# A change to a kernel

A Trainium2 kernel in raw Bass. Each change is traced through the code before it is run; then its result is given, and at the end why.

## The inputs

From the reference program:

~~~python
kernel_name = 'mk_adaln_d1_jaxref_r2_1c199f'
~~~

The reference program's inputs, by name, type and shape:

~~~text
L0_attn_x: float32 [1, 8192, 512]
L0_attn_Wq: float32 [1024, 512]
L0_attn_Wk: float32 [1024, 512]
L0_attn_Wv: float32 [1024, 512]
L0_attn_Wo: float32 [512, 1024]
L0_attn_Wg: float32 [1024, 512]
L0_attn_Wog: float32 [1024, 512]
L0_attn_Wd: float32 [16, 512]
L0_attn_bd: float32 [16]
L0_attn_norm_w: float32 [1024]
L0_ffn_W_r: float32 [512, 512]
L0_ffn_W_k: float32 [512, 512]
L0_ffn_W_v: float32 [512, 512]
L0_ffn_mu_r: float32 [512]
L0_ffn_mu_k: float32 [512]
L0_c: float32 [1, 512]
L0_wmod: float32 [512, 3072]
~~~

## The kernel

This version passes the check below. Parts that the changes do not touch are left out, as marked.

~~~python
from contextlib import ExitStack
import concourse.bass as bass
from concourse import mybir
F32 = mybir.dt.float32
F32R = mybir.dt.float32r
BF16 = mybir.dt.bfloat16
ALU = mybir.AluOpType
ACT = mybir.ActivationFunctionType
P = 128
DM = 512
HID = 1024
H = 16
DH = HID // H
TOK = 8192
CH = 128
NC = 2
T = NC * CH
NT = TOK // T
KD = DM // P
NP = HID // P
LN_EPS = 1e-5
RMS_EPS = 1.1920928955078125e-07
SA, CA, GA, SB, CB, GB = range(6)
def hold(eng, sem, value):
    if isinstance(value, int) and value <= 0:
        return
    eng.wait_ge(sem, value)
def signals(nc, ctx, prefix, names):
    return {n: ctx.enter_context(nc.semaphore(f"{prefix}_{n}")) for n in names.split()}
def three_passes(nc, out, w_hi, w_lo, x_hi, x_lo, first, last):
    nc.tensor.matmul(out, w_hi, x_hi, start=first, stop=False)
    nc.tensor.matmul(out, w_hi, x_lo, start=False, stop=False)
    return nc.tensor.matmul(out, w_lo, x_hi, start=False, stop=last)
def norm_parts(nc, ctx, name, sets):
    n = {"s": signals(nc, ctx, name, "x stats mv var_eps rstd xn")}
    for part, shape in (("x", [P, NC, DM]), ("stats", [P, sets, NC, 6]), ("mv", [P, sets, NC, 2]),
                        ("var_eps", [P, sets, NC]), ("rstd", [P, sets, NC])):
        n[part] = ctx.enter_context(nc.sbuf_tensor(f"{name}_norm_{part}", shape, F32))
    return n
def prepare(nc, t, jobs, name, norm, x_first, first=None):
    NS, NB = 4, 4
    is_mod = [len(job) == 2 for job in jobs]
    scales = [not m and job[1] is not None for m, job in zip(is_mod, jobs)]
    before = lambda flags, n: sum(flags[:n])
    banks_before = lambda n: 4 * (n - before(is_mod, n))
    with ExitStack() as ctx:
        stage = [ctx.enter_context(nc.sbuf_tensor(f"{name}_stage{n}", [P, 4, 512], F32)) for n in range(NS)]
        scaled = ctx.enter_context(nc.sbuf_tensor(f"{name}_scaled", [P, 4, 512], F32))
        sign = ctx.enter_context(nc.sbuf_tensor(f"{name}_sign", [P, 4, KD], F32))
        sums = ctx.enter_context(nc.sbuf_tensor(f"{name}_sums", [P, 2, 512], F32))
        bank = [ctx.enter_context(nc.psum_tensor(f"{name}_ps{n}", [P, 512], F32)) for n in range(NB)]
        mod_ps = [ctx.enter_context(nc.psum_tensor(f"{name}_mod{n}", [P, 512], F32)) for n in range(2)]
        s = signals(nc, ctx, name, "turned hi lo scaled read sum mod_out gate step "
                    "small filled masks exp one silu wd wd_hi mu")
        loaded = [ctx.enter_context(nc.semaphore(f"{name}_loaded{n}")) for n in range(NS)]
        if first:
            NV = 2 * KD + NP
            wd_rows = ctx.enter_context(nc.sbuf_tensor("wd_rows", [H, DM], F32))
            vec_rows = ctx.enter_context(nc.sbuf_tensor("vec_rows", [NV, P], F32))
            c_col = ctx.enter_context(nc.sbuf_tensor("c_col", [P, KD], F32))
            silu = ctx.enter_context(nc.sbuf_tensor("silu", [P, 3, KD], F32))
            wd_ps = ctx.enter_context(nc.psum_tensor("wd_ps", [P, 512], F32))
        block = ctx.enter_context(nc.Block())
        @block.sync
        def _(sp):
            for n, job in enumerate(jobs):
                if n >= NS:
                    m = n - NS
                    if scales[m]:
                        sp.wait_ge(s["scaled"], before(scales, m + 1))
                    else:
                        sp.wait_ge(s["read"], m + 1)
                sp.dma_start(stage[n % NS][:, :, :], job[0]).then_inc(loaded[n % NS], 16)
                if n == 1:
                    sp.dma_start(norm["x"][:, :, :], x_first).then_inc(norm["s"]["x"], 16)
                if n == 0 and first:
                    sp.dma_start(c_col[:, :], first["c"].rearrange("a (p t) -> (a p) t", t=KD)).then_inc(s["small"], 16)
                    sp.dma_start(wd_rows[:, :], first["wd"]).then_inc(s["small"], 16)
                    for vec, r0, rows in (("mu_r", 0, KD), ("mu_k", KD, KD), ("norm_w", 2 * KD, NP)):
                        sp.dma_start(vec_rows[r0:r0 + rows, :],
                                     first[vec].rearrange("(t p) -> t p", p=P)).then_inc(s["small"], 16)
                    sp.dma_start(t["bd"][:, :], first["bd"].rearrange("(h a) -> h a", a=1)).then_inc(s["small"], 16)
        @block.tensor
        def _(pe):
            if first:
                pe.wait_ge(s["masks"], 1)
            for n, job in enumerate(jobs):
                if is_mod[n]:
                    m = before(is_mod, n)
                    pe.wait_ge(s["sum"], KD * (m + 1))
                    hold(pe, s["mod_out"], m - 1)
                    for b in range(KD):
                        last = nc.tensor.matmul(mod_ps[m % 2][:, b:b + 1], sums[:, m % 2, b * P:(b + 1) * P],
                                                t["ones"][:, 0:1], start=True, stop=True)
                    last.then_inc(s["read"], 1)
                    continue
                if scales[n]:
                    pe.wait_ge(s["scaled"], before(scales, n + 1))
                else:
                    pe.wait_ge(loaded[n % NS], 16 * (n // NS + 1))
                src = scaled if scales[n] else stage[n % NS]
                for k in range(4):
                    m = banks_before(n) + k
                    hold(pe, s["lo"], m - NB + 1)
                    for r in range(4):
                        last = nc.tensor.transpose(bank[m % NB][:, r * P:(r + 1) * P], src[:, r, k * P:(k + 1) * P],
                                                   t["ident"][:, :])
                    if k < 3:
                        last.then_inc(s["turned"], 1)
                last.then_inc(s["read"], 1)
                if n == 1 and first:
                    pe.wait_ge(s["small"], 16 * 6)
                    for k in range(KD):
                        nc.tensor.transpose(wd_ps[:, k * H:(k + 1) * H], wd_rows[:, k * P:(k + 1) * P],
                                            t["ident"][0:H, 0:H])
                    nc.tensor.transpose(wd_ps[:, KD * H:KD * H + NV], vec_rows[:, :],
                                        t["ident"][0:NV, 0:NV]).then_inc(s["wd"], 1)
        def bank_ready(eng, n, k):
            if k < 3:
                eng.wait_ge(s["turned"], 3 * (n - before(is_mod, n)) + k + 1)
            else:
                eng.wait_ge(s["read"], n + 1)
        @block.gpsimd
        def _(pool):
            if first:
                pool.wait_ge(s["filled"], 1)
                one = t["ones"][:, :]
                nc.gpsimd.affine_select(out=t["ident"][:, :], in_=one, compare_op=ALU.is_equal, fill=0.0, base=0,
                                        pattern=[[-1, P]], channel_multiplier=1)
                nc.gpsimd.affine_select(out=t["upto"][:, :], in_=one, compare_op=ALU.is_ge, fill=0.0, base=0,
                                        pattern=[[1, P]], channel_multiplier=-1)
                nc.gpsimd.affine_select(out=t["after"][:, :], in_=one, compare_op=ALU.is_gt, fill=0.0, base=0,
                                        pattern=[[-1, P]], channel_multiplier=1).then_inc(s["masks"], 1)
            pool.wait_ge(norm["s"]["var_eps"], 1)
            nc.gpsimd.tensor_tensor(norm["rstd"][:, 0, :], norm["var_eps"][:, 0, :], t["minus_half"][:, 0:NC],
                                    ALU.pow).then_inc(norm["s"]["rstd"], 1)
            for n, job in enumerate(jobs):
                if scales[n]:
                    if before(scales, n) == 0:
                        pool.wait_ge(s["gate"], sum(1 for m, q in zip(is_mod, jobs) if m and q[1] in (GA, GB)))
                    pool.wait_ge(loaded[n % NS], 16 * (n // NS + 1))
                    earlier = [m for m in range(n) if scales[m]]
                    if earlier:
                        pool.wait_ge(s["read"], earlier[-1] + 1)
                    for r in range(4):
                        last = nc.gpsimd.tensor_scalar(scaled[:, r, :], stage[n % NS][:, r, :], job[1][:, r:r + 1],
                                                       1.0, ALU.mult, ALU.mult)
                    last.then_inc(s["scaled"], 1)
        @block.scalar
        def _(act):
            if first:
                nc.scalar.preload_act_table_set("natural_log_exp_and_others")
                act.wait_ge(s["small"], 16 * 6)
                nc.scalar.activation(silu[:, 0, :], c_col[:, :], ACT.Exp, scale=-1.0).then_inc(s["exp"], 1)
            for n, job in enumerate(jobs):
                if is_mod[n]:
                    continue
                for k, (hi, _, col_scale) in enumerate(job[2]):
                    m = banks_before(n) + k
                    bank_ready(act, n, k)
                    if col_scale is None:
                        nc.scalar.copy(hi, bank[m % NB][:, :]).then_inc(s["hi"], 1)
                    else:
                        nc.scalar.activation(hi, bank[m % NB][:, :], ACT.Copy, scale=col_scale).then_inc(s["hi"], 1)
        @block.vector
        def _(dve):
            if first:
                nc.vector.memset(t["ones"][:, :], 1.0).then_inc(s["filled"], 1)
                nc.vector.memset(t["minus_half"][:, :], -0.5)
                nc.vector.memset(t["zeros"][:, :], 0.0)
                dve.wait_ge(s["exp"], 1)
                nc.vector.tensor_scalar(silu[:, 1, :], silu[:, 0, :], 1.0, None, ALU.add).then_inc(s["one"], 1)
                dve.wait_ge(s["one"], 1)
                nc.vector.reciprocal(silu[:, 2, :], silu[:, 1, :]).then_inc(s["one"], 1)
                dve.wait_ge(s["one"], 2)
                nc.vector.tensor_tensor(t["silu_c"][:, :], c_col[:, :], silu[:, 2, :], ALU.mult).then_inc(s["silu"], 1)
                dve.wait_ge(s["masks"], 1)
                nc.vector.tensor_copy(t["after_r"][:, :], t["after"][:, :])
            def finish_mod(n):
                v, m = jobs[n][1], before(is_mod, n)
                gates = sum(1 for mod, job in zip(is_mod[:n], jobs) if mod and job[1] in (GA, GB))
                dve.wait_ge(s["read"], n + 1)
                nc.vector.tensor_copy(t["mod"][:, v, :], mod_ps[m % 2][:, 0:KD]).then_inc(s["mod_out"], 1)
                dve.wait_ge(s["mod_out"], m + 1)
                g = t["mod"][:, v, :]
                if v in (CA, CB):
                    nc.vector.tensor_scalar(t["ca1" if v == CA else "cb1"][:, :], g, 1.0, None, ALU.add)
                if v in (GA, GB):
                    nc.vector.tensor_scalar(sign[:, 0, :], g, 0.0, 2.0, ALU.is_ge, ALU.mult)
                    nc.vector.scalar_tensor_tensor(out=sign[:, 1, :], in0=g, scalar=-1.0, in1=g, op0=ALU.mult,
                                                   op1=ALU.max).then_inc(s["step"], 1)
                    dve.wait_ge(s["step"], 2 * gates + 1)
                    nc.vector.tensor_scalar(sign[:, 2, :], sign[:, 1, :], 0.25, None, ALU.max)
                    nc.vector.tensor_scalar(sign[:, 3, :], sign[:, 0, :], -1.0, None, ALU.add).then_inc(s["step"], 1)
                    dve.wait_ge(s["step"], 2 * gates + 2)
                    nc.vector.tensor_tensor(t["ga" if v == GA else "gb"][:, :], sign[:, 2, :], sign[:, 3, :],
                                            ALU.mult).then_inc(s["gate"], 1)
                    dve.wait_ge(s["gate"], gates + 1)
            unfinished = None
            for n, job in enumerate(jobs):
                if n == 2:
                    dve.wait_ge(norm["s"]["x"], 16)
                    for c in range(NC):
                        last = nc.vector.bn_stats(norm["stats"][:, 0, c, :], norm["x"][:, c, :])
                    last.then_inc(norm["s"]["stats"], 1)
                    dve.wait_ge(norm["s"]["stats"], 1)
# ... lines 207 to 209 left out
                    dve.wait_ge(norm["s"]["mv"], 1)
                    nc.vector.tensor_scalar(norm["var_eps"][:, 0, :], norm["mv"][:, 0, :, 1], LN_EPS, None,
                                            ALU.add).then_inc(norm["s"]["var_eps"], 1)
                if n == 4:
# ... lines 214 to 218 left out
                if is_mod[n]:
                    m = before(is_mod, n)
                    dve.wait_ge(loaded[n % NS], 16 * (n // NS + 1))
                    for k in range(KD):
                        rows, weight = stage[n % NS][:, k, :], t["silu_c"][:, k:k + 1]
                        if k == 0:
                            if first:
                                dve.wait_ge(s["silu"], 1)
                            nc.vector.tensor_scalar(sums[:, m % 2, :], rows, weight, None, ALU.mult).then_inc(s["sum"], 1)
                        else:
                            dve.wait_ge(s["sum"], KD * m + k)
                            nc.vector.scalar_tensor_tensor(out=sums[:, m % 2, :], in0=rows, scalar=weight, in1=sums[:, m % 2, :],
                                                           op0=ALU.mult, op1=ALU.add).then_inc(s["sum"], 1)
                    if unfinished is not None:
                        finish_mod(unfinished)
                    unfinished = n
                    continue
                if unfinished is not None:
                    finish_mod(unfinished)
                    unfinished = None
                for k, (hi, lo, col_scale) in enumerate(job[2]):
                    m = banks_before(n) + k
                    dve.wait_ge(s["hi"], m + 1)
                    if col_scale is None:
                        nc.vector.tensor_tensor(lo, bank[m % NB][:, :], hi.bitcast(F32),
                                                ALU.subtract).then_inc(s["lo"], 1)
# ... lines 245 to 260 left out
KINDS = "gqk"
USES = [(kind, b) for b in range(4) for kind in KINDS] + [("v", 0), ("v", 1)]
USES += [(kind, b) for b in range(4, NP) for kind in KINDS] + [("v", 2), ("v", 3)]
BY_ACT = [u for u in USES if u[0] != "k"]
NU, NA = len(USES), len(BY_ACT)
def attention_pass(nc, t, W, norm, x_v, o_v):
    with ExitStack() as ctx:
        def sb(name, shape, dt=F32):
            return ctx.enter_context(nc.sbuf_tensor(name, shape, dt))
        def ps(name, shape):
            return ctx.enter_context(nc.psum_tensor(name, shape, F32))
# ... lines 272 to 312 left out
        store = [ctx.enter_context(nc.semaphore(f"a_store{n}")) for n in range(2)]
        block = ctx.enter_context(nc.Block())
        def evacuated(eng, i, u):
            if u < 0:
                i, u = i - 1, u + NU
                if isinstance(i, int) and i < 0:
                    return
            kind, b = USES[u]
            if kind == "k":
                hold(eng, s["k"], NP * i + b + 1)
            else:
                hold(eng, s["by_act"], NA * i + BY_ACT.index(USES[u]) + 1)
        def proj_done(i, use):
            return NU * i + USES.index(use) + 1
        def act_done(i, use):
            return NA * i + BY_ACT.index(use) + 1
        def sp_tile(sp, i, gla, proj, prep):
            j = i - 1
            if prep:
                hold(sp, s["xT"], KD * (i + 1))
                sp.dma_start(x[:, :, :], x_v[i + 1]).then_inc(s["x"], 16)
            if gla:
                for p in range(NP):
                    sp.wait_ge(s["o"], NP * j + p + 1)
                    sp.dma_start(o_v[j, :, :, p * P:(p + 1) * P], o[:, p % 2, :, :]).then_inc(store[p % 2], 16)
        @block.sync
        def _(sp):
            sp_tile(sp, 0, False, True, True)
            sp_tile(sp, 1, True, True, True)
            with sp.Fori(2, NT - 1) as i:
                sp_tile(sp, i, True, True, True)
            sp_tile(sp, NT - 1, True, True, False)
            sp_tile(sp, NT, True, False, False)
            for n in range(2):
                sp.wait_ge(store[n], 16 * NP // 2 * NT)
# ... lines 348 to 363 left out
        def turn_x(pe, n):
            pe.wait_ge(s["xn"], NC * (n + 1))
            hold(pe, s["hT"], KD * n)
            hold(pe, s["w_new"], n)
            for k in range(KD):
                for c in range(NC):
                    last = nc.tensor.transpose(psT[:, k, c * CH:(c + 1) * CH], x[:, c, k * P:(k + 1) * P],
                                               t["ident"][:, :])
                last.then_inc(s["xT"], 1)
        def pe_tile(pe, i, gla, proj, prep):
            j = i - 1
            for p in range(NP):
                n = NP * j + p
                if gla:
# ... lines 378 to 385 left out
                    for c in range(NC):
                        cols = slice(c * CH, (c + 1) * CH)
                        last = three_passes(nc, psS[:, 2 * c:2 * c + 2, :], k_hi[:, cols], k_lo[:, cols],
                                            q_hi[:, c, :, :], q_lo[:, c, :, :], True, True)
                    last.then_inc(s["score"], 1)
# ... lines 391 to 449 left out
        def _(pe):
            turn_x(pe, 0)
            pe_tile(pe, 0, False, True, True)
            pe_tile(pe, 1, True, True, True)
            with pe.Fori(2, NT - 1) as i:
                pe_tile(pe, i, True, True, True)
            pe_tile(pe, NT - 1, True, True, False)
            pe_tile(pe, NT, True, False, False)
        def affine_h(act, n):
            hold(act, s["h_lo"], KD * n)
            for k in range(KD):
                act.wait_ge(s["xT"], KD * n + 2 * (k // 2) + 2)
                nc.scalar.activation(hT[:, k, :], psT[:, k, :], ACT.Identity, bias=t["mod"][:, SA, k:k + 1],
                                     scale=t["ca1"][:, k:k + 1]).then_inc(s["hT"], 1)
        def round_h(act, i):
            act.wait_ge(s["hT"], KD * (i + 1))
            hold(act, s["proj"], NU * i)
            for k in range(KD):
                nc.scalar.copy(h_hi[:, k, :], hT[:, k, :]).then_inc(s["h_hi"], 1)
        def copy_v(act, i, b):
            c, half = b % 2, b // 2
            act.wait_ge(s["proj"], proj_done(i, ("v", b)))
            hold(act, s["gla"], NP * (i - 1) + 4 * (half + 1))
            nc.scalar.copy(v[:, c, half * 512:(half + 1) * 512],
                           psJ[USES.index(("v", b)) % 2][:, :]).then_inc(s["by_act"], 1)
        def copy_qg(act, i, b):
            act.wait_ge(s["proj"], proj_done(i, ("g", b)))
            hold(act, s["gate2"], NP * i + b)
            nc.scalar.activation(gate[:, 0, :], psJ[USES.index(("g", b)) % 2][:, 0:T], ACT.Exp,
                                 scale=-1.0).then_inc(s["by_act"], 1)
            act.wait_ge(s["proj"], proj_done(i, ("q", b)))
            hold(act, s["gla"], NP * (i - 1) + b + 1)
            nc.scalar.copy(q[:, b, :], psJ[USES.index(("q", b)) % 2][:, 0:T]).then_inc(s["by_act"], 1)
        def round_pair(act, i, p):
            n = NP * i + p
            hold(act, s["k"], n + 1)
            act.wait_ge(s["by_act"], act_done(i, ("q", p)))
            hold(act, s["score"], n)
            nc.scalar.copy(k_hi[:, :], kg[:, p, :])
            for h in range(2):
                r = slice(h * DH, (h + 1) * DH)
                last = nc.scalar.copy(q_hi[r, :, h, :], q[r, p, :].rearrange("p (c t) -> p c t", c=NC))
            last.then_inc(s["kq_hi"], 1)
# ... lines 493 to 532 left out
        def _(act):
            affine_h(act, 0)
            act.wait_ge(s["zero"], 1)
            act_tile(act, 0, False, True, True)
            act_tile(act, 1, True, True, True)
            with act.Fori(2, NT - 1) as i:
                act_tile(act, i, True, True, True)
            act_tile(act, NT - 1, True, True, False)
            act_tile(act, NT, True, False, False)
        def norm_stats(dve, n):
            dve.wait_ge(s["x"], 16 * (n + 1))
            for c in range(NC):
                last = nc.vector.bn_stats(stats[:, c, :], x[:, c, :])
            last.then_inc(s["stats"], 1)
            dve.wait_ge(s["stats"], n + 1)
            nc.vector.memset(tick[:, 0:1], 0.0)
            for c in range(NC):
                last = nc.vector.bn_aggr(mv[:, c, :], stats[:, c, :])
            last.then_inc(s["mv"], 1)
            dve.wait_ge(s["mv"], n + 1)
            nc.vector.tensor_scalar(var_eps[:, :], mv[:, :, 1], LN_EPS, None, ALU.add).then_inc(s["var_eps"], 1)
        def norm_x(dve, n):
            dve.wait_ge(s["rstd"], n + 1)
            for c in range(NC):
                nc.vector.tensor_scalar(x[:, c, :], x[:, c, :], mv[:, c, 0:1], rstd[:, c:c + 1], ALU.subtract,
                                        ALU.mult).then_inc(s["xn"], 1)
        def rest_h(dve, i, k):
            dve.wait_ge(s["h_hi"], KD * i + k + 1)
            nc.vector.tensor_tensor(h_lo[:, k, :], hT[:, k, :], h_hi[:, k, :].bitcast(F32),
                                    ALU.subtract).then_inc(s["h_lo"], 1)
        def gate_start(dve, i, b):
            dve.wait_ge(s["by_act"], act_done(i, ("g", b)))
            nc.vector.tensor_scalar(gate[:, 1, :], gate[:, 0, :], 1.0, None, ALU.add).then_inc(s["gate1"], 1)
            dve.wait_ge(s["gate1"], NP * i + b + 1)
            nc.vector.reciprocal(gate[:, 2, :], gate[:, 1, :]).then_inc(s["gate2"], 1)
        def gate_end(dve, i, b):
            dve.wait_ge(s["gate2"], NP * i + b + 1)
            dve.wait_ge(s["proj"], proj_done(i, ("k", b)))
            hold(dve, s["gla"], NP * (i - 1) + b + 1)
            nc.vector.tensor_tensor(kg[:, b, :], psJ[USES.index(("k", b)) % 2][:, 0:T], gate[:, 2, :],
                                    ALU.mult).then_inc(s["k"], 1)
        def rest_q(dve, i, p):
            dve.wait_ge(s["kq_hi"], NP * i + p + 1)
            for h in range(2):
                r = slice(h * DH, (h + 1) * DH)
                last = nc.vector.tensor_tensor(q_lo[r, :, h, :], q[r, p, :].rearrange("p (c t) -> p c t", c=NC),
                                               q_hi[r, :, h, :].bitcast(F32), ALU.subtract)
            last.then_inc(s["q_lo"], 1)
        def dve_tile(dve, i, gla, proj, prep):
            j = i - 1
            for p in range(NP):
# ... lines 584 to 624 left out
                if p == 2 and proj:
                    dve.wait_ge(s["z"], i + 1)
                    nc.vector.tensor_scalar(zt[:, 0, :], psZ, t["bd"][:, 0:1], None, ALU.add).then_inc(s["zb"], 1)
                    dve.wait_ge(s["zb"], i + 1)
                    nc.vector.scalar_tensor_tensor(out=zt[:, 1, :], in0=zt[:, 0, :], scalar=-1.0, in1=zt[:, 0, :],
                                                   op0=ALU.mult, op1=ALU.min).then_inc(s["softin"], 1)
                if p == 3 and proj:
# ... lines 632 to 634 left out
                    dve.wait_ge(s["soft"], i + 1)
                    nc.vector.tensor_scalar(zt[:, 4, :], zt[:, 1, :], -1.0, None, ALU.mult).then_inc(s["gT"], 1)
                if p == 5 and proj:
                    dve.wait_ge(s["g_turned"], i + 1)
# ... lines 639 to 675 left out
        def _(dve):
            nc.vector.memset(state[:, :, :], 0.0)
            nc.vector.memset(mid[:, :], 0.0)
            nc.vector.memset(q_lo[:, :, :, :].bitcast(F32), 0.0)
            nc.vector.memset(q_hi[:, :, :, :].bitcast(F32), 0.0).then_inc(s["zero"], 1)
            dve.wait_ge(s["zero"], 1)
            dve_tile(dve, 0, False, True, True)
            dve_tile(dve, 1, True, True, True)
            with dve.Fori(2, NT - 1) as i:
                dve_tile(dve, i, True, True, True)
            dve_tile(dve, NT - 1, True, True, False)
            dve_tile(dve, NT, True, False, False)
        def rsqrt(pool, n):
            pool.wait_ge(s["var_eps"], n + 1)
            nc.gpsimd.tensor_tensor(rstd[:, :], var_eps[:, :], t["minus_half"][:, 0:NC], ALU.pow).then_inc(s["rstd"], 1)
        def spread_g(pool, i, p):
            if p == 0:
                pool.wait_ge(s["g"], i + 1)
            hold(pool, s["a"], NP * i + p)
            for dst, g in ((r_hi, g_hi), (r_lo, g_lo)):
                gg = g[:, :].bitcast(F32).rearrange("p (c h) -> p c h", c=NC)[:, :, 2 * p:2 * p + 2]
                last = nc.gpsimd.tensor_tensor(dst[:, :, :, :], gg.unsqueeze(3).to_broadcast([P, NC, 2, CH]),
                                               t["upto"][:, :].unsqueeze(1).unsqueeze(1).to_broadcast([P, NC, 2, CH]),
                                               ALU.mult)
            last.then_inc(s["r"], 1)
        def rest_k(pool, i, p):
            pool.wait_ge(s["kq_hi"], NP * i + p + 1)
            nc.gpsimd.tensor_tensor(k_lo[:, :], kg[:, p, :], k_hi[:, :].bitcast(F32), ALU.subtract).then_inc(s["k_lo"], 1)
# ... lines 704 to 724 left out
        def _(pool):
            pool_tile(pool, 0, False, True, True)
            pool_tile(pool, 1, True, True, True)
            with pool.Fori(2, NT - 1) as i:
                pool_tile(pool, i, True, True, True)
            pool_tile(pool, NT - 1, True, True, False)
            pool_tile(pool, NT, True, False, False)
def output_pass(nc, t, W, norm, x_v, o_v, out_v):
    with ExitStack() as ctx:
        def sb(name, shape, dt=F32):
            return ctx.enter_context(nc.sbuf_tensor(name, shape, dt))
        def ps(name, shape):
            return ctx.enter_context(nc.psum_tensor(name, shape, F32))
# ... lines 738 to 741 left out
        o = sb("o_rows", [P, NC, HID])
        og = sb("og", [P, 2, 512])
        z_hi = sb("z_hi", [P, NP, T], F32R)
        z_lo = sb("z_lo", [P, NP, T], F32R)
# ... lines 746 to 765 left out
        psK = psW + psG
        s = signals(nc, ctx, "b", "xb ol xT hT h_hi h_lo og sg sq ve3 rstd3 z tz zh zl wo x1 "
                 "st2 mv2 ve2 rstd2 xn2 xT2 h2 prev mixr xr_hi xr prevk mixk xk_hi xk last rr rs kt relu k2 ka_hi ka "
                 "kv fin1 fin keep store zero")
        s.update({"xa": norm["s"]["x"], "st1": norm["s"]["stats"], "mv1": norm["s"]["mv"],
# ... lines 771 to 788 left out
        def _(sp):
            sp.dma_start(o[:, :, :], o_v[0]).then_inc(s["ol"], 16)
            sp_tile(sp, 0, True, False, True)
            sp_tile(sp, 1, True, True, True)
            with sp.Fori(2, NT - 1) as i:
                sp_tile(sp, i, True, True, True)
            sp_tile(sp, NT - 1, True, True, False)
            sp_tile(sp, NT, False, True, False)
            sp.wait_ge(s["store"], 16 * NC * NT)
        def turn(pe, src, sem):
            for k in range(KD):
                for c in range(NC):
                    last = nc.tensor.transpose(psT[:, k, c * CH:(c + 1) * CH], src[:, c, k * P:(k + 1) * P],
                                               t["ident"][:, :])
                last.then_inc(sem, 1)
        def rows_product(bank, a_hi, a_lo, w, c, half, blocks, ready=()):
            for k in range(blocks):
                for at, eng, sem, value in ready:
                    if at == k:
                        eng.wait_ge(sem, value)
                ah, al = (a[:, k, c * CH:(c + 1) * CH] for a in (a_hi, a_lo))
                wh, wl = (a[:, k, half * 512:(half + 1) * 512] for a in w)
                last = three_passes(nc, bank[:, :], ah, al, wh, wl, k == 0, k == blocks - 1)
            return last
        def pe_tile(pe, i, att, ffn, prep):
            j = i - 1
            def turn_z(n):
                c, half = n // 2, n % 2
                pe.wait_ge(s["z"], 4 * i + n + 1)
                if n < 2:
                    pe.wait_ge(s["sg"], 4 * i + 3 + n)
                if n == 2:
                    hold(pe, s["fin1"], NC * j)
                for b in range(4):
                    last = nc.tensor.transpose(psZ[n][:, b * CH:(b + 1) * CH],
                                               o[:, c, (4 * half + b) * P:(4 * half + b + 1) * P], t["ident"][:, :])
                last.then_inc(s["tz"], 1)
            if att:
                pe.wait_ge(s["h_lo"], i + 1)
                for n in range(4):
                    if n < 2:
                        hold(pe, s["relu"], KD * (i - 1))
                    else:
                        pe.wait_ge(s["sg"], 4 * i + n - 1)
                    rows_product(psG[n % 2], h_hi, h_lo, W["og"], n // 2, n % 2, KD).then_inc(s["og"], 1)
            if att:
                turn_z(0)
# ... lines 836 to 858 left out
            if ffn:
# ... lines 860 to 862 left out
                for n in range(KD):
                    for k in range(KD):
                        wh, wl = (a[:, k, n * P:(n + 1) * P] for a in W["k2"])
                        last = three_passes(nc, psK[n][:, 0:T], wh, wl, xk_hi[:, k, :], xk_lo[:, k, :], k == 0,
                                            k == KD - 1)
                    last.then_inc(s["kt"], 1)
                pe.wait_ge(s["rs"], NC * (j + 1))
                for c in range(NC):
                    ready = [(k, pe, s["ka"], KD * j + k + 1) for k in range(KD)]
                    rows_product(psR[c], ra_hi, ra_lo, W["v2"], c, 0, KD, ready if c == 0 else ()).then_inc(s["kv"], 1)
        @block.tensor
        def _(pe):
            pe.wait_ge(s["xn"], NC)
            turn(pe, xn, s["xT"])
            pe_tile(pe, 0, True, False, True)
            pe_tile(pe, 1, True, True, True)
            with pe.Fori(2, NT - 1) as i:
                pe_tile(pe, i, True, True, True)
            pe_tile(pe, NT - 1, True, True, False)
            pe_tile(pe, NT, False, True, False)
        def affine_h(act, n, blocks):
            hold(act, s["h_lo"], n)
            for k in blocks:
                act.wait_ge(s["xT"], KD * n + 2 * (k // 2) + 2)
                nc.scalar.activation(hT[:, k, :], psT[:, k, :], ACT.Identity, bias=t["mod"][:, SA, k:k + 1],
                                     scale=t["ca1"][:, k:k + 1]).then_inc(s["hT"], 1)
        def act_tile(act, i, att, ffn, prep):
            j = i - 1
            def copy_z(n):
                c, half = n // 2, n % 2
                act.wait_ge(s["tz"], 4 * i + n + 1)
                nc.scalar.copy(z_hi[:, 4 * half:4 * half + 4, c * CH:(c + 1) * CH],
                               psZ[n][:, :].rearrange("p (b t) -> p b t", b=4)).then_inc(s["zh"], 1)
            if att:
# ... lines 897 to 899 left out
                for c in range(NC):
                    hold(act, s["sq"], NC * i + c)
                    nc.scalar.activation(og[:, :, :], o[:, c, :].rearrange("p (b d) -> p b d", b=2), ACT.Square,
                                         accum_out=ss[:, c:c + 1]).then_inc(s["sq"], 1)
                act.wait_ge(s["sq"], NC * (i + 1))
                for n in range(4):
                    act.wait_ge(s["og"], 4 * i + n + 1)
                    if n > 1:
                        act.wait_ge(s["z"], 4 * i + n - 1)
                    nc.scalar.activation(og[:, n % 2, :], psG[n % 2][:, :], ACT.Sigmoid).then_inc(s["sg"], 1)
                hold(act, s["wo"], NC * i)
                copy_z(0)
                copy_z(1)
            if ffn:
                hold(act, s["last"], j + 1)
                for k in range(KD):
                    act.wait_ge(s["xT2"], KD * j + 2 * (k // 2) + 2)
                    nc.scalar.activation(h2[:, k, 1:T + 1], psT[:, k, :], ACT.Identity, bias=t["mod"][:, SB, k:k + 1],
                                         scale=t["cb1"][:, k:k + 1]).then_inc(s["h2"], 1)
            if att:
# ... lines 920 to 928 left out
            if ffn:
                for n in range(KD):
                    act.wait_ge(s["kt"], KD * j + n + 1)
                    hold(act, s["ka"], KD * j + n - 1 if n else KD * j)
                    nc.scalar.activation(relu[:, n % 2, 0, :], psK[n][:, 0:T], ACT.Relu).then_inc(s["relu"], 1)
                    act.wait_ge(s["relu"], KD * j + n + 1)
                    nc.scalar.activation(relu[:, n % 2, 1, :], relu[:, n % 2, 0, :], ACT.Square).then_inc(s["k2"], 1)
                    if prep and n in (1, 2):
                        affine_h(act, i + 1, (n + 1,))
        @block.scalar
        def _(act):
            affine_h(act, 0, range(KD))
            act.wait_ge(s["zero"], 1)
            act_tile(act, 0, True, False, True)
            act_tile(act, 1, True, True, True)
            with act.Fori(2, NT - 1) as i:
                act_tile(act, i, True, True, True)
            act_tile(act, NT - 1, True, True, False)
            act_tile(act, NT, False, True, False)
        def row_stats(dve, which, src, n, st, m, ve):
            for c in range(NC):
                last = nc.vector.bn_stats(stats[:, which, c, :], src[:, c, :])
            last.then_inc(st, 1)
            dve.wait_ge(st, n + 1)
            nc.vector.memset(tick[:, 0:1], 0.0)
            for c in range(NC):
                last = nc.vector.bn_aggr(mv[:, which, c, :], stats[:, which, c, :])
            last.then_inc(m, 1)
            dve.wait_ge(m, n + 1)
            nc.vector.tensor_scalar(var_eps[:, which, :], mv[:, which, :, 1], LN_EPS, None, ALU.add).then_inc(ve, 1)
        def split_h(dve, n):
            dve.wait_ge(s["hT"], KD * (n + 1))
            hold(dve, s["og"], 4 * n)
            nc.vector.tensor_copy(h_hi[:, :, :], hT[:, :, :]).then_inc(s["h_hi"], 1)
            dve.wait_ge(s["h_hi"], n + 1)
            nc.vector.tensor_tensor(h_lo[:, :, :], hT[:, :, :], h_hi[:, :, :].bitcast(F32),
                                    ALU.subtract).then_inc(s["h_lo"], 1)
        def norm_first(dve, n):
            dve.wait_ge(s["rstd1"], n + 1)
            for c in range(NC):
                nc.vector.tensor_scalar(xn[:, c, :], xn[:, c, :], mv[:, 0, c, 0:1], rstd[:, 0, c:c + 1], ALU.subtract,
                                        ALU.mult).then_inc(s["xn"], 1)
        def norm_second(dve, n):
            dve.wait_ge(s["rstd2"], n + 1)
            hold(dve, s["xT2"], KD * n)
            for c in range(NC):
                nc.vector.tensor_scalar(x2n[:, c, :], x1[:, c, :], mv[:, 1, c, 0:1], rstd[:, 1, c:c + 1],
                                        ALU.subtract, ALU.mult).then_inc(s["xn2"], 1)
        def shift_mix(dve, j, m, hi, lo, s_prev, s_mix, s_hi, s_lo):
            for k in range(KD):
                last = nc.vector.tensor_scalar(prev[:, k, :], h2[:, k, 0:T], t["one_minus_mu"][:, m, k:k + 1], None,
                                               ALU.mult)
            last.then_inc(s_prev, 1)
            dve.wait_ge(s_prev, j + 1)
            for k in range(KD):
                last = nc.vector.scalar_tensor_tensor(out=mix[:, k, :], in0=h2[:, k, 1:T + 1],
                                                      scalar=t["mu"][:, m, k:k + 1], in1=prev[:, k, :],
                                                      op0=ALU.mult, op1=ALU.add)
            last.then_inc(s_mix, 1)
            dve.wait_ge(s_mix, j + 1)
            nc.vector.tensor_copy(hi[:, :, :], mix[:, :, :]).then_inc(s_hi, 1)
            dve.wait_ge(s_hi, j + 1)
            nc.vector.tensor_tensor(lo[:, :, :], mix[:, :, :], hi[:, :, :].bitcast(F32), ALU.subtract).then_inc(s_lo, 1)
        def dve_tile(dve, i, att, ffn, prep):
            j = i - 1
            if prep:
                dve.wait_ge(s["xa"], 16 * (i + 2))
                row_stats(dve, 0, xn, i + 1, s["st1"], s["mv1"], s["ve1"])
            if att:
                dve.wait_ge(s["sq"], NC * (i + 1))
                nc.vector.tensor_scalar(var_eps[:, 2, :], ss[:, :], 1.0 / HID, RMS_EPS, ALU.mult,
                                        ALU.add).then_inc(s["ve3"], 1)
                for n in range(4):
                    c, half = n // 2, n % 2
                    dve.wait_ge(s["sg"], 4 * i + n + 1)
                    rows = o[:, c, half * 512:(half + 1) * 512]
                    nc.vector.tensor_tensor(rows, rows, og[:, n % 2, :], ALU.mult).then_inc(s["z"], 1)
                hold(dve, s["wo"], NC * i)
                for n in range(4):
                    c, half = n // 2, n % 2
                    dve.wait_ge(s["zh"], 4 * i + n + 1)
                    d = (slice(None), slice(4 * half, 4 * half + 4), slice(c * CH, (c + 1) * CH))
                    nc.vector.tensor_tensor(z_lo[d], psZ[n][:, :].rearrange("p (b t) -> p b t", b=4),
                                            z_hi[d].bitcast(F32), ALU.subtract).then_inc(s["zl"], 1)
            if ffn:
                dve.wait_ge(s["h2"], KD * (j + 1))
                hold(dve, s["kv"], NC * j)
                shift_mix(dve, j, 0, ra_hi, ra_lo, s["prev"], s["mixr"], s["xr_hi"], s["xr"])
                hold(dve, s["kt"], KD * j)
                dve.wait_ge(s["xr"], j + 1)
                shift_mix(dve, j, 1, xk_hi, xk_lo, s["prevk"], s["mixk"], s["xk_hi"], s["xk"])
                dve.wait_ge(s["xk"], j + 1)
                nc.vector.tensor_copy(h2[:, :, 0:1], h2[:, :, T:T + 1]).then_inc(s["last"], 1)
            if prep:
                norm_first(dve, i + 1)
            if att:
                dve.wait_ge(s["rstd3"], i + 1)
                dve.wait_ge(s["xb"], 16 * (i + 1))
                for c in range(NC):
                    dve.wait_ge(s["wo"], NC * i + c + 1)
                    nc.vector.scalar_tensor_tensor(out=x1[:, c, :], in0=psW[c][:, :], scalar=rstd[:, 2, c:c + 1],
                                                   in1=x1[:, c, :], op0=ALU.mult, op1=ALU.add).then_inc(s["x1"], 1)
                dve.wait_ge(s["x1"], NC * (i + 1))
                row_stats(dve, 1, x1, i, s["st2"], s["mv2"], s["ve2"])
            if ffn:
                dve.wait_ge(s["rr"], NC * (j + 1))
                for n in range(KD):
                    dve.wait_ge(s["k2"], KD * j + n + 1)
                    nc.vector.tensor_copy(ra_hi[:, n, :], relu[:, n % 2, 1, :]).then_inc(s["ka_hi"], 1)
                    dve.wait_ge(s["ka_hi"], KD * j + n + 1)
                    nc.vector.tensor_tensor(ra_lo[:, n, :], relu[:, n % 2, 1, :], ra_hi[:, n, :].bitcast(F32),
                                            ALU.subtract).then_inc(s["ka"], 1)
            if prep:
                split_h(dve, i + 1)
            if att:
                norm_second(dve, i)
            if ffn:
                for c in range(NC):
                    dve.wait_ge(s["kv"], NC * j + c + 1)
                    nc.vector.tensor_tensor(r[:, c, :], psR[c][:, :], r[:, c, :], ALU.mult).then_inc(s["fin1"], 1)
                    dve.wait_ge(s["fin1"], NC * j + c + 1)
                    nc.vector.tensor_tensor(r[:, c, :], x1_old[:, c, :], r[:, c, :], ALU.add).then_inc(s["fin"], 1)
            if att:
                hold(dve, s["fin"], NC * i)
                nc.vector.tensor_copy(x1_old[:, :, :], x1[:, :, :]).then_inc(s["keep"], 1)
        @block.vector
        def _(dve):
            nc.vector.memset(h2[:, :, 0:1], 0.0).then_inc(s["zero"], 1)
            dve.wait_ge(s["zero"], 1)
            nc.vector.memset(tick[:, 0:1], 0.0).then_inc(s["last"], 1)
            split_h(dve, 0)
            dve_tile(dve, 0, True, False, True)
            dve_tile(dve, 1, True, True, True)
            with dve.Fori(2, NT - 1) as i:
                dve_tile(dve, i, True, True, True)
            dve_tile(dve, NT - 1, True, True, False)
            dve_tile(dve, NT, False, True, False)
        def rsqrt(pool, which, n, ready, done):
            pool.wait_ge(ready, n + 1)
            nc.gpsimd.tensor_tensor(rstd[:, which, :], var_eps[:, which, :], t["minus_half"][:, 0:NC],
                                    ALU.pow).then_inc(done, 1)
        def pool_tile(pool, i, att, ffn, prep):
            if prep:
                rsqrt(pool, 0, i + 1, s["ve1"], s["rstd1"])
            if att:
                rsqrt(pool, 2, i, s["ve3"], s["rstd3"])
                rsqrt(pool, 1, i, s["ve2"], s["rstd2"])
        @block.gpsimd
        def _(pool):
            pool_tile(pool, 0, True, False, True)
            pool_tile(pool, 1, True, True, True)
            with pool.Fori(2, NT - 1) as i:
                pool_tile(pool, i, True, True, True)
            pool_tile(pool, NT - 1, True, True, False)
def adaln_gla_block(nc, x, wq, wk, wv, wo, wg, wog, wd, bd, norm_w, w_r, w_k, w_v, mu_r, mu_k, c, wmod, out):
    o_rows = nc.dram_tensor("o_rows_dram", (TOK, HID), F32).ap()
    x_v = x.rearrange("a (i c p) d -> (a i) p c d", c=NC, p=CH)
    out_v = out.rearrange("a (i c p) d -> (a i) p c d", c=NC, p=CH)
    o_v = o_rows.rearrange("(i c p) d -> i p c d", c=NC, p=CH)
    with ExitStack() as ctx:
        t = {}
        for name, shape, dt in (
            ("ones", [P, P], F32), ("ident", [P, P], F32), ("upto", [P, P], F32), ("after", [P, P], F32),
            ("after_r", [P, P], F32R), ("zeros", [P, 1], F32), ("minus_half", [P, 4], F32), ("bd", [H, 1], F32),
            ("mu", [P, 2, KD], F32), ("one_minus_mu", [P, 2, KD], F32), ("norm_w", [P, NP], F32),
            ("silu_c", [P, KD], F32), ("mod", [P, 6, KD], F32), ("ca1", [P, KD], F32), ("cb1", [P, KD], F32),
            ("ga", [P, KD], F32), ("gb", [P, KD], F32), ("wd_hi", [P, KD, H], F32R), ("wd_lo", [P, KD, H], F32R),
        ):
            t[name] = ctx.enter_context(nc.sbuf_tensor(f"c_{name}", shape, dt))
        small = {"c": c, "wd": wd, "bd": bd, "mu_r": mu_r, "mu_k": mu_k, "norm_w": norm_w}
        wmod_v = wmod.rearrange("(p t) (v n) -> v p t n", t=KD, v=6)
        def pair(ctx2, name, blocks, width):
            return [ctx2.enter_context(nc.sbuf_tensor(f"w_{name}_{part}", [P, blocks, width], F32R))
                    for part in ("hi", "lo")]
        def rows(w, n):
            return w.rearrange("(n r p) d -> n p r d", r=4, p=P)[n]
        with ExitStack() as first:
            W = {name: pair(first, name, KD, HID) for name in "qgkv"}
            jobs = []
            for name, w in (("q", wq), ("g", wg), ("k", wk), ("v", wv)):
                for n in range(2):
                    cols = [(*(a[:, k, n * 512:(n + 1) * 512] for a in W[name]), None) for k in range(KD)]
                    jobs.append((rows(w, n), None, cols))
                if name == "g":
                    jobs += [(wmod_v[v], v) for v in (SA, CA)]
            norm = norm_parts(nc, first, "an", 1)
            prepare(nc, t, jobs, "p", norm, x_v[0], small)
            attention_pass(nc, t, W, norm, x_v, o_v)
        with ExitStack() as second:
            W = {"og": pair(second, "og", KD, HID), "o": pair(second, "o", NP, DM)}
            for name in ("r", "k2", "v2"):
                W[name] = pair(second, name, KD, DM)
            cols = {name: [(*(a[:, k, :] for a in W[name]), None) for k in range(KD)] for name in ("r", "k2", "v2")}
            og, o = [], []
            for n in range(2):
                og.append((rows(wog, n), None, [(*(a[:, k, n * 512:(n + 1) * 512] for a in W["og"]), None)
                                                for k in range(KD)]))
                o.append((wo.rearrange("(r p) (n d) -> n p r d", p=P, n=2)[n], t["ga"],
                          [(*(a[:, 4 * n + k, :] for a in W["o"]), t["norm_w"][:, 4 * n + k:4 * n + k + 1])
                           for k in range(4)]))
            mod = {v: (wmod_v[v], v) for v in (GA, GB, SB, CB)}
            jobs = [mod[GA], mod[GB], og[0], o[0], og[1], o[1], mod[SB], (rows(w_v, 0), t["gb"], cols["v2"]),
                    mod[CB], (rows(w_r, 0), None, cols["r"]), (rows(w_k, 0), None, cols["k2"])]
            norm = norm_parts(nc, second, "bn", 3)
            prepare(nc, t, jobs, "s", norm, x_v[0])
            output_pass(nc, t, W, norm, x_v, o_v, out_v)
_INS = ["L0_attn_x", "L0_attn_Wq", "L0_attn_Wk", "L0_attn_Wv", "L0_attn_Wo", "L0_attn_Wg", "L0_attn_Wog", "L0_attn_Wd",
        "L0_attn_bd", "L0_attn_norm_w", "L0_ffn_W_r", "L0_ffn_W_k", "L0_ffn_W_v", "L0_ffn_mu_r", "L0_ffn_mu_k", "L0_c",
        "L0_wmod"]
def kernel(**inputs):
    import numpy as _np
    import concourse.bacc as _bacc
    from concourse import mybir as _mybir
    from concourse.bass_utils import run_bass_kernel_spmd as _run
    nc = _bacc.Bacc("TRN2", target_bir_lowering=False, num_devices=1)
    arrays, args = {}, []
    for name in _INS:
        a = _np.ascontiguousarray(inputs[name])
        arrays[f"in_{name}_dram"] = a
        args.append(nc.dram_tensor(f"in_{name}_dram", a.shape, _mybir.dt.from_np(a.dtype), kind="ExternalInput").ap())
    out = nc.dram_tensor("out_0_dram", (1, TOK, DM), _mybir.dt.float32, kind="ExternalOutput").ap()
    adaln_gla_block(nc, *args, out)
    r = _run(nc, [arrays], core_ids=[0])
    return r.results[0]["out_0_dram"]
~~~

## The check

Each version is built for the chip and then run in the instruction-level simulator with its race detector on. The run must end, and the outputs must be finite and agree with the reference within bounds. A version can fail by a data race, a semaphore race, a deadlock, NaN or inf, wrong values, a read of memory that it has not written, or a refusal by the build. The simulator fills memory that was never written with NaN and refuses most reads of bytes that still belong to an earlier tile.

## Change 1, to the kernel above

~~~diff
--- before.py
+++ after.py
@@ -3,7 +3,6 @@
 from concourse import mybir
 F32 = mybir.dt.float32
 F32R = mybir.dt.float32r
-BF16 = mybir.dt.bfloat16
 ALU = mybir.AluOpType
 ACT = mybir.ActivationFunctionType
 P = 128
@@ -1127,8 +1126,8 @@
                           [(*(a[:, 4 * n + k, :] for a in W["o"]), t["norm_w"][:, 4 * n + k:4 * n + k + 1])
                            for k in range(4)]))
             mod = {v: (wmod_v[v], v) for v in (GA, GB, SB, CB)}
-            jobs = [mod[GA], mod[GB], og[0], o[0], og[1], o[1], mod[SB], (rows(w_v, 0), t["gb"], cols["v2"]),
-                    mod[CB], (rows(w_r, 0), None, cols["r"]), (rows(w_k, 0), None, cols["k2"])]
+            jobs = [mod[GA], mod[GB], og[0], o[0], og[1], o[1], mod[SB], mod[CB],
+                    (rows(w_v, 0), t["gb"], cols["v2"]), (rows(w_r, 0), None, cols["r"]), (rows(w_k, 0), None, cols["k2"])]
             norm = norm_parts(nc, second, "bn", 3)
             prepare(nc, t, jobs, "s", norm, x_v[0])
             output_pass(nc, t, W, norm, x_v, o_v, out_v)
~~~

### Trace

1. Hunks.
- Hunk 1 drops the module name `BF16`.
- Hunk 2 reorders the second `jobs` list. `mod[CB]` moves from index 8 to 7, and the `w_v` job scaled by `t["gb"]` moves from 7 to 8. It affects stage slots n % 4, `sums`, `mod_ps`, `bank`, `scaled`, and the semaphores `loaded`, `read`, `scaled`, `sum`, `mod_out`, `turned`, `hi`, `lo`.

2. Is `BF16` still used? The printed lines name it only in its definition; buffers are `F32` or `F32R`. No printed line fails by it, and left-out lines cannot be examined.

3. New tables. The order is 0 GA, 1 GB, 2 og0, 3 o0, 4 og1, 5 o1, 6 SB, 7 CB, 8 v2, 9 r, 10 k2. `is_mod` is true at 0, 1, 6, 7; `scales` is true at 3, 5, 8. For n=8, `banks_before` is 4*(8-4)=16, and v2 previously had 4*(7-3)=16. Job 9 has 20, job 10 has 24. Bank numbering is continuous.

4. Stage loads on SP.
- n=4: `read` >= 1. n=5: `read` >= 2. n=6: `read` >= 3.
- n=7 (slot 3): m=3 scales, so `scaled` >= 1, after Pool has read o0.
- n=8 (slot 0): m=4, so `read` >= 5, after the og1 transposes.
- n=9 (slot 1): m=5 scales, so `scaled` >= 2.
- n=10 (slot 2): m=6 is a modulation, so `read` >= 7.

Could job 10 overwrite slot 2 while Vector still reads SB? PE increments `read` for job 6 only after `sum` >= KD*(m+1) = 12, and those sums are Vector completions reading slot 2. The reuse is ordered. Slot 3 with CB has no successor.

5. Load counts. Job 7 on Vector waits `loaded[3]` >= 32: jobs 3 and 7 give 16 each. Job 8 on Pool waits `loaded[0]` >= 48: jobs 0, 4, 8. Could two loads on one semaphore be in flight together? Job 4 is issued after `read` >= 1, which implies job 0 landed; job 8 after `read` >= 5, which implies job 4 landed. Job 7 follows `scaled` >= 1, which implies job 3 landed. The full-16 rule holds.

6. Sums. Job 6 has m=2, slot 0; job 7 has m=3, slot 1. Does job 6 overwrite `sums` slot 0 under the PE? `finish_mod(0)` waited `read` >= 1 earlier. For slot 1, `finish_mod(1)` at job 2 waited `read` >= 2. Inside job 7 the waits are `sum` >= 13, 14, 15, and Vector's own increments supply them. Job 7's first write touches only slot 1 while PE may read slot 0, so the bytes are disjoint.

7. Modulation PSUM. PE job 6 holds `mod_out` >= 1, job 7 holds `mod_out` >= 2; both come from GA and GB. Vector then runs `finish_mod(6)` on `mod_ps[0]` while PE may write `mod_ps[1]`. Each is `[P, 512]` F32, 2048 bytes, one whole bank, so the PSUM collision rule in the Trainium skill's page on PSUM is not touched.

8. Deadlock between Vector and PE? Vector at job 7 forms its sums, then waits `read` >= 7. PE job 6 needs `sum` >= 12, already given, and its earlier transposes need `lo` counts from jobs 2 to 4, which Vector finished. PE job 7 needs `sum` >= 16, given before `finish_mod(6)`. At job 8 Vector calls `finish_mod(7)`, waiting `read` >= 8 and own `mod_out` >= 4. No cycle appears. Job 7's load needs Pool's first scaling, behind two `gate` increments from jobs 0 and 1.

9. Scaled job 8. Pool has `earlier` = [3, 5] and waits `read` >= 6, after o1's transposes of `scaled`. PE waits `scaled` >= 3, matching three scaling jobs. `t["gb"]` was written by `finish_mod(1)` and its `gate` increment is covered by Pool's wait for 2 at job 3.

10. Banks for job 8. PE at m=16 holds `lo` >= 13, the release of bank 0's m=12. ACT and Vector read after `turned` >= 13, 14, 15 and, at k=3, `read` >= 9. `turned` reaches 12 after four earlier nonmodulation jobs, so 13 is job 8's first. ACT skips both modulations by `continue`.

11. Is `cb1` finished before its reader? `finish_mod(7)` writes it without an increment. The reader is `scale=t["cb1"]` on Scalar in the later Block of `output_pass`, and the write now comes one job earlier, with jobs 8 to 10 behind it. `t["mod"][:, CB, :]` is read by its own `mod_out` wait. The norm work at n == 2 and n == 4 precedes the swap.

12. Weighing: all counts derive from the list and stay consistent. The riskiest access is the back-to-back CB sums before SB is finished, closed by the two-slot `sums` and the `read` >= 2 that `finish_mod(1)` waited for. The forecast is a pass.

Verdict before the run: it passes the check (chance of passing: 95 in 100).

### Result

The version passed the check.

## Why change 1 passed

A near version read memory that it had not written, or went out of bounds:

~~~text
RuntimeError: Attempt to read data for sbuf tensor c_cb1 (id: 20) accessed memory that's uninitialized
~~~

From that version to this one:

~~~diff
--- before.py
+++ after.py
@@ -4,5 +4,4 @@
 F32 = mybir.dt.float32
 F32R = mybir.dt.float32r
-BF16 = mybir.dt.bfloat16
 ALU = mybir.AluOpType
 ACT = mybir.ActivationFunctionType
@@ -1128,6 +1127,6 @@
                            for k in range(4)]))
             mod = {v: (wmod_v[v], v) for v in (GA, GB, SB, CB)}
-            jobs = [mod[GA], mod[GB], og[0], og[1], o[0], (rows(w_r, 0), None, cols["r"]), o[1], (rows(w_k, 0), None, cols["k2"]),
-                    (rows(w_v, 0), t["gb"], cols["v2"]), mod[SB], mod[CB]]
+            jobs = [mod[GA], mod[GB], og[0], o[0], og[1], o[1], mod[SB], mod[CB],
+                    (rows(w_v, 0), t["gb"], cols["v2"]), (rows(w_r, 0), None, cols["r"]), (rows(w_k, 0), None, cols["k2"])]
             norm = norm_parts(nc, second, "bn", 3)
             prepare(nc, t, jobs, "s", norm, x_v[0])
~~~

The fragile place is the deferred finish of a modulation job. Vector forms the sums, sets `unfinished = n` and leaves by `continue`; `finish_mod` runs only when a later job reaches `if unfinished is not None:`. The printed lines show no other call, though some lines of `prepare` are left out.

In this version `mod[CB]` is job 7 and the scaled `w_v` job is job 8. Job 7 finishes SB, then job 8 calls `finish_mod(7)`. That call copies CB into `t["mod"]` and writes `cb1` by adding 1.0. `output_pass` later reads it through `scale=t["cb1"][:, k:k + 1]`.

The near version ended its list with `mod[SB], mod[CB]`. CB's job finished SB, but no job followed to finish CB. Its message names `c_cb1` as uninitialized, exactly the tensor that this call should write. The message names no reader; that activation is the likely one. The rule comes from the code: a modulation job needs a later job in the same list. The message bears it out, because a flush after the loop would have written `cb1`.

On a chip. No chip run of this version is shown, and a pass in the simulator leaves that open.

The trace in hindsight. The forecast was right. Step 8 decides it with "At job 8 Vector calls `finish_mod(7)`", and step 11 ties that call to `cb1` and its reader, with three jobs behind CB. The recount agrees: `banks_before` gives 16, 20 and 24; job 7 waits `sum` at 13, 14 and 15; job 8 waits `turned` at 13, 14 and 15, then `read` at 9. Step 12 ranked the back-to-back sums as the riskiest access, whereas the near run points to the missing finish of a last modulation. Step 2 could not examine left-out uses of `BF16`; the pass settles that none broke this build. The pass also bears out that no deadlock or race arose in the simulator.

To carry over. When jobs are reordered in a loop that finishes one job during a later one, check that every deferred job still has a successor, or that a flush follows the loop, before its result is read.
